# A change to a kernel

A Trainium2 kernel in raw Bass. Each change is traced through the code before it is run; then its result is given, and at the end why.

## The kernel

This version passes the check below. Parts that the changes do not touch are left out, as marked.

~~~python
from contextlib import ExitStack, contextmanager
import concourse.bass as bass
from concourse import mybir
P = 128
F32 = mybir.dt.float32
I32 = mybir.dt.int32
U32 = mybir.dt.uint32
ALU = mybir.AluOpType
ACT = mybir.ActivationFunctionType
AX_X = mybir.AxisListType.X
PE_ENGINE = mybir.EngineType.PE
DVE_ENGINE = mybir.EngineType.DVE
# ... lines 13 to 17 left out
QUAD = 32
# ... lines 19 to 23 left out
class HiddenSems:
    def __init__(self, tr, xt, h, act, lg):
        self.tr, self.xt, self.h, self.act, self.lg = tr, xt, h, act, lg
class RouteSems(HiddenSems):
    def __init__(self, xn, tr, xt, h, act, lg, st, flat, ranks, ranks_sb, mask, tiles, dest):
        super().__init__(tr, xt, h, act, lg)
        self.xn, self.st = xn, st
        self.flat, self.ranks, self.ranks_sb, self.mask, self.tiles, self.dest = flat, ranks, ranks_sb, mask, tiles, dest
# ... lines 32 to 35 left out
def build(nc, x, adj_t, bias_io, gate_w, gate_b, w1, b1, wg, bg, wd, bd, g0_w, g0_b, g1_w, g1_b, wih_t, whh_t, bih, bhh,
          router_t, up_t, down_t, out):
    TOK, D = x.shape
    NTILE = TOK // P
    N = adj_t.shape[0]
    MC = N // P
    E = router_t.shape[1]
# ... lines 43 to 50 left out
    HALVES = 2
    NH = NTILE // HALVES
    NSLOT0 = NTILE + E
    PARTS = ((0, 3 * NH // 4), (3 * NH // 4, 3 * NH // 2), (3 * NH // 2, NTILE))
# ... lines 55 to 63 left out
    with ExitStack() as ctx:
# ... lines 65 to 82 left out
        xt = [sb(f"xt{u}", [P, 8 * P]) for u in range(2)]
        ident = sb("ident", [P, P])
        before = sb("before", [P, P])
        ones = sb("ones", [P, P])
# ... lines 87 to 124 left out
        LG = sb("LG", [P, NTILE, E])
# ... lines 126 to 133 left out
        bank = [ctx.enter_context(nc.psum_tensor(f"bank{i}", [P, BANK], F32)) for i in range(8)]
        def view(region, at, *shape):
# ... lines 136 to 139 left out
            v = region[:, at:at + n]
# ... lines 141 to 178 left out
        LATE = NA // HALVES
# ... lines 180 to 200 left out
        def route_sems(tag, hidden):
            return RouteSems(*(None if n in ("hidden", "gelu") and not hidden else sem(f"{tag}_{n}") for n in (
                "normed", "transposed", "copied", "hidden", "gelu", "logits", "staged",
                "softmax", "ranks", "ranks_copied", "mask", "tiles", "places")))
        rb, rd = route_sems("b1", True), route_sems("d1", False)
# ... lines 206 to 211 stand in the diff
        class RouteSpace:
            def __init__(self, region, at, region2=None, at2=0, nt=NH):
                n = E * nt
                if region2 is None:
                    region2, at2 = region, at + 4 * n
                self.oh = [view(region, at + k * n, E, nt) for k in range(2)]
                self.mask, self.tot = (view(region, at + k * n, E, nt) for k in (2, 3))
                self.cum, self.rank, self.w1, self.w2 = (view(region2, at2 + k * n, E, nt) for k in range(4))
                self.tables = region[:, at:at + 4 * n]
# ... lines 221 to 231 left out
        te = sb("te", [P, HALVES * NSLOT0])
        te1 = te[:, 0:NS]
        assert NS <= HALVES * NSLOT0
        def by_token(v):
            return v.rearrange("p e t -> p (e t)").rearrange("p (t e) -> p t e", e=E)
        def flat(v):
            return v.rearrange("p e t -> p (e t)")
# ... lines 239 to 241 left out
        b2_tr, b2_xt, b2_h, b2_act, b2_y, b2_yo = (sem("b2_" + n) for n in "tr xt h act y yo".split())
# ... lines 243 to 248 left out
        CHOICE_TURNS = {PARTS[0][1] // 8: 0, PARTS[1][1] // 8: 1}
# ... lines 250 to 260 left out
        l_x, l_g, l_act, l_ig, l_fc, l_c, l_tc, l_h = (sem("l_" + n) for n in "x g act ig fc c tc h".split())
        gb = [[view(R2, WK + (u * GATES + k) * BANK, BANK) for k in range(GATES)] for u in range(2)]
        cst = [view(R3, u * BANK, BANK) for u in range(2)]
        tcs = [view(R3, (2 + u) * BANK, BANK) for u in range(2)]
        hst = [view(R3, (4 + u) * BANK, BANK) for u in range(2)]
# ... lines 266 to 277 stand in the diff
        ROWS_ON_ACT = 44
        d2_in = [sem("d2_in0"), sem("d2_in1")]
        d2_tr, d2_xt, d2_h, d2_silu, d2_m, d2_y, d2_yo = (
            sem("d2_" + n) for n in "tr xt h silu m y yo".split())
        d2_up_in = [sem(f"d2_up_in{j}") for j in range(8)]
        d2_meta, d2_meta_step = sem("d2_meta"), sem("d2_meta_step")
# ... lines 284 to 295 left out
        both = [view(R1, t0 % NH * 2 * D, n, 2, D) for t0, n in D3_BLOCKS]
# ... lines 297 to 318 left out
        for step in lstm_steps:
            gates_before.append(gates_before[-1] + len(gates_of(step[1])))
            sums_before.append(sums_before[-1] + (step[1] > 0))
# ... lines 322 to 338 left out
        def run_pairs(eng, first, end, body):
            at = first
            if at % 2:
                body(at, at // 2, 1)
                at += 1
            n = (end - at) // 2
            with eng.Fori(0, n) as h:
                for j in range(2):
                    body(2 * h + (at + j), h + at // 2, j)
            if (end - at) % 2:
# ... lines 349 to 352 left out
        def turns(eng, half, body):
            straight = 1 if half == 0 else 0
            if straight:
                body(0, 0)
            with eng.Fori(0, NGH // 2 - straight) as h:
                h0 = h + straight
# ... lines 359 to 365 stand in the diff
        def _(sp):
            for g in range(NX):
                sp.dma_start(X[:, 8 * g:8 * g + 8, :],
                             x.rearrange("(t p) d -> p t d", p=P)[:, 8 * g:8 * g + 8, :]).then_inc(x_in[g], 16)
                if g == 0:
# ... lines 371 to 378 left out
            for rows in (sorted_in, expert_in):
                zv = rows.rearrange("(p n) d -> p (n d)", p=P)
# ... lines 381 to 383 left out
            def rows_of(rows, g, n):
                return rows[bass.ds(g * (n * P), n * P), :].rearrange("(t p) d -> p t d", p=P)
# ... lines 386 to 418 left out
            def d2_weights(g, first=0, end=8):
                at = slot_of(8 * g)
                _, er = nc.values_load_multi_w_load_instructions(
                    tile_e[0:1, at + first:at + end], engines=[SP_ENGINE], min_val=0, max_val=E - 1,
                    skip_runtime_bounds_check_because="clamped to the last expert where it is computed")
                for j in range(first, end):
                    if g > 0:
                        sp.wait_ge(d2_h, 8 * g - 7 + j)
                    elif j == 4:
                        sp.wait_ge(l_g, HALVES * gates_before[NL])
# ... lines 429 to 446 left out
            sp.wait_ge(rd.tiles, 1)
# ... lines 448 to 452 left out
            for g in range(1, ND2):
                if g + 1 < ND2 and g + 1 not in READY:
                    d2_load(g + 1)
                if g == READY[0]:
                    sp.wait_ge(rd.tiles, 2)
                elif g == READY[1]:
                    sp.wait_ge(rd.tiles, 3)
                if g == ND2 - 2:
# ... lines 461 to 468 left out
                if g == ND2 - 1:
# ... lines 470 to 476 left out
        def _(pool):
            def step(ins):
# ... lines 479 to 482 left out
            step(pool.memset(ident[:, :], 0.0))
            step(pool.affine_select(out=ident[:, :], in_=ident[:, :], compare_op=ALU.not_equal, fill=1.0, base=0,
# ... lines 485 to 488 left out
            step(pool.memset(ones[:, :], 1.0))
            step(pool.affine_select(out=before[:, :], in_=ones[:, :], compare_op=ALU.is_gt, fill=0.0, base=0,
# ... lines 491 to 499 left out
            def ln_finish(lo, hi, negated, done):
# ... lines 501 to 505 left out
                step(pool.tensor_tensor(v, ve, vo, ALU.add))
                pool.tensor_scalar(MEAN[:, lo:hi], s, 0.5, None, ALU.mult)
                pool.tensor_scalar(v, v, 1.0 / D, LN_EPS, ALU.mult, ALU.add)
                step(pool.tensor_scalar(d, d, 0.5, None, ALU.mult))
                step(pool.tensor_tensor(d, d, d, ALU.mult))
                step(pool.tensor_tensor(v, v, d, ALU.add))
                step(pool.tensor_scalar(guess, v.bitcast(I32), -0.5, float(RSQRT_MAGIC), ALU.mult, ALU.add))
                y = guess.bitcast(F32)
                for i in range(3):
                    step(pool.tensor_tensor(t, y, y, ALU.mult))
                    step(pool.tensor_tensor(t, t, v, ALU.mult))
                    step(pool.tensor_scalar(t, t, -0.5, 1.5, ALU.mult, ALU.add))
                    ins = pool.tensor_tensor(RSTD[:, lo:hi], y, t, ALU.mult)
                    if i < 2 or negated:
                        step(ins)
                    y = RSTD[:, lo:hi]
                if negated:
                    step(pool.tensor_tensor(t, MEAN[:, lo:hi], RSTD[:, lo:hi], ALU.mult))
# ... lines 524 to 540 left out
            def pause():
                step(pool.memset(pause_p[:, :], 0.0))
            def scatter_b(b):
                pool.wait_ge(rb.dest, b + 1)
# ... lines 545 to 547 left out
                for t in range(lo, hi):
                    i = t - lo
                    if b == 0:
                        pool.wait_ge(rb.h, KH * NG // 2 + 7 + 3 * i // 4)
                    elif b == 1 and i < 10:
                        pool.wait_ge(rb.h, KH * NG - 9 + i)
                    elif b == 1:
# ... lines 555 to 561 left out
            def scatter_d():
                pool.wait_ge(rd.dest, 1)
# ... lines 564 to 570 left out
            def gather(lo, hi, done):
# ... lines 572 to 576 left out
                for t in range(lo, hi):
# ... lines 578 to 580 left out
                    elif i < 3 * NGH:
# ... lines 582 to 588 left out
            def rows_home(i):
                pool.wait_ge(d2_yo, i + 1)
# ... lines 591 to 601 left out
            def rows_in(b):
                pool.wait_ge(rd.dest, b + 1)
                lo, hi = BATCHES[b]
                for i in range(2 * (hi - lo)):
                    t, k = lo + i // 2, i % 2
                    pool.wait_ge(d2_h, IN_AT[b - 1] + 5 * i // 8)
# ... lines 608 to 613 left out
            for i in range(HOME_FIRST):
                if i in LN_AT:
                    t_finish(1, LN_AT.index(i), NGH // 2)
                rows_home(i)
            rows_in(1)
            for i in range(HOME_FIRST, HOME_MORE):
                rows_home(i)
            rows_in(2)
            for i in range(HOME_MORE, 8 * ND2):
                pool.wait_ge(d2_h, min(HOME_REST + 5 * (i - HOME_MORE) // 8, 8 * ND2))
                rows_home(i)
        @block.scalar
        def _(act):
            def copy_xt(r, g, u):
                act.wait_ge(r.tr, g + 1)
                act.activation(xt[u][:, 0:BANK], bank[u][:, :], ACT.Copy).then_inc(r.xt, 1)
# ... lines 630 to 635 left out
            def z_copy(g):
                if g >= 2:
                    act.wait_ge(z_z, g - 1)
                for h in range(2):
                    act.wait_ge(z_tr, 2 * g + h + 1)
                    act.activation(zt[g % 2][:, h * BANK:(h + 1) * BANK], bank[h][:, :], ACT.Copy).then_inc(z_xt, 1)
            def z_part_copy(i):
# ... lines 643 to 646 left out
                rows = 2 * QUAD * (end - first)
                act.activation(zp[0:rows, :], bank[6][0:rows, :], ACT.Copy).then_inc(z_pc, 1)
# ... lines 649 to 652 left out
            def a_gated(g, first, end):
# ... lines 654 to 657 left out
                for j in range(first, end):
                    t = 8 * g + j % 8
                    if j < 8:
                        ins = act.activation(q2[:, j, :], bias_sb[:, j % MC, 1, :], ACT.Copy, scale=sg[:, t, 1:2])
                    else:
                        ins = act.activation(q3[:, j - 8, :], XN[:, t, :], ACT.Copy, scale=sg[:, t, 2:3])
                    if j == 7:
                        ins.then_inc(a_c2, 1)
                    elif j == 15:
                        ins.then_inc(a_c3, 1)
            act.wait_ge(const_ready, 1)
            act.activation(GT[:, 0:1], ones[:, 0:1], ACT.Gelu)
# ... lines 670 to 687 left out
            def b1_copy(b):
                act.wait_ge(rb.tr, b + 1)
                act.activation(xt[b // 2 % 2][:, b % 2 * BANK:(b % 2 + 1) * BANK], bank[b % 2][:, :], ACT.Copy).then_inc(rb.xt, 1)
            def b1_gelu(b, c):
                act.wait_ge(rb.h, KH * b + c + 1)
                if c == 0 and b >= 2:
                    act.wait_ge(b1_part, b - 1)
                act.activation(Ht[b % 2][:, c, :], bank[2 + c % 2][:, :], ACT.Gelu, bias=b1_sb[:, c:c + 1]).then_inc(rb.act, 1)
            def b1_part_copy(b):
                act.wait_ge(b1_part, b + 1)
# ... lines 698 to 709 stand in the diff
                act.activation(w.exps, w.exps, ACT.Exp).then_inc(r.flat, 1)
            b1_copy(0)
            b1_copy(1)
            for p in range(NA):
                g = p + 2
                for c in range(KH):
# ... lines 716 to 720 left out
                    if c == (0 if p in CHOICE_TURNS else 2) and p > 0:
                        b1_part_copy(2 * p - 1)
                for c in range(KH):
# ... lines 724 to 727 left out
                        a_gated(g, 14, 16)
                    if p < 2 and c == 1:
                        z_part_copy(3 + p)
                    if c == 1:
                        b1_part_copy(2 * p)
# ... lines 733 to 739 stand in the diff
                    route_exp(0, rb, CHOICE_TURNS[p])
            b1_part_copy(NG - 1)
            copy_xt(r2, 0, 0)
            def hidden_body(r):
                def body(g, k, u, first, last):
                    for c in range(KH):
                        act.wait_ge(r.h, KH * g + c + 1)
                        if c == 0 and not known_below(g, 2):
                            act.wait_ge(r.lg, g - 1)
                        act.activation(Ht[u][:, c, :], bank[2 + c][:, :], ACT.Gelu, bias=b1_sb[:, c:c + 1]).then_inc(r.act, 1)
# ... lines 750 to 756 stand in the diff
            def r_copy(half, g, source):
                n = half * NGH + g
                act.wait_ge(rd.tr, n + 1)
                if g >= 2:
                    act.wait_ge(rd.lg, n - 1)
                act.activation(r_cols[half][g % 2], source[:, :], ACT.Copy).then_inc(rd.xt, 1)
            def g_mixed(half, i):
# ... lines 764 to 767 left out
                act.activation(axt[i % 2], bank[0][:, :], ACT.Copy).then_inc(c1_axc, 1)
# ... lines 769 to 790 left out
            for half in range(HALVES):
                act.wait_ge(b3_x, (half + 1) * NH)
                g_act(half)
                for n, (p, t, s, w0, cw) in enumerate(lstm_steps):
# ... lines 795 to 799 left out
                        act.wait_ge(l_g, gates0 + gates_before[n] + i + 1)
                        act.activation(gb[s][k][:, 0:c], bank[4 * s + k][:, 0:c], funcs[k],
                                       bias=lb_sb[:, (p - 1) * GATES + k:(p - 1) * GATES + k + 1]).then_inc(l_act, 1)
                    act.wait_ge(l_c, steps0 + n + 1)
                    act.activation(tcs[s][:, 0:c], cst[s][:, 0:c], ACT.Tanh).then_inc(l_tc, 1)
# ... lines 805 to 811 stand in the diff
                if g >= 2:
                    act.wait_ge(d2_h, 8 * (g - 1))
                act.activation(xt[g % 2][:, h * BANK:(h + 1) * BANK], bank[0][:, :], ACT.Copy).then_inc(d2_xt, 1)
            def rows_out(i):
                act.wait_ge(d2_y, i + 1)
                act.wait_ge(d2_meta, i // 8 + 1)
                act.activation(yd[i // 8][:, i % 8, :], bank[6 + i % 2][:, 0:D], ACT.Copy,
                               scale=slot_gate[:, i:i + 1]).then_inc(d2_yo, 1)
            def r_norm(g):
                act.wait_ge(t_rstd, NGH // 2 + 1 + g // (NGH // 2))
                if g == 0:
                    act.wait_ge(s_scat[1][0], 32 * NH)
                for t in range(4 * g, 4 * g + 4):
                    q = NH + t
                    ins = act.activation(XR[:, t, 0:D], X[:, q, :], ACT.Identity, scale=RSTD[:, q:q + 1],
                                         bias=NMR[:, q:q + 1])
                ins.then_inc(rd.xn, 1)
            def d2_act(i):
                g, j = i // 8, i % 8
                if i in R_AT:
                    r_copy(1, R_AT[i], bank[1])
                act.wait_ge(d2_h, i + 1)
                if i >= 2:
                    act.wait_ge(d2_m, i - 1)
                act.activation(sl[j % 2][0:HC, :], bank[2 + 2 * (j % 2)][0:HC, 0:KU * P], ACT.Silu).then_inc(d2_silu, 1)
                if j == 2 and g > 0:
                    d2_rows(g, 1)
                if j == 6 and g + 1 < ND2:
                    d2_rows(g + 1, 0)
                if 2 <= i < ROWS_ON_ACT + 2:
                    rows_out(i - 2)
                if i in XN_ACT_AT:
                    r_norm(XN_ACT_AT[i])
# ... lines 845 to 852 stand in the diff
                d2_act(i)
        @block.tensor
        def _(pe):
            def load_experts(first, n):
                _, r = nc.values_load_multi_w_load_instructions(
# ... lines 858 to 862 left out
            for m in range(MC):
                mm = pe.matmul(bank[3][:, 0:N], ones[:, :], adj_sb[:, m, :], start=(m == 0), stop=(m == MC - 1))
            mm.then_inc(row_sums, 1)
            def z_transposes(g):
                for h in range(2):
# ... lines 868 to 873 left out
                    if g >= 4:
                        pe.wait_ge(rb.xt, 2 * ((g - 4) // 2) + h + 1)
# ... lines 876 to 889 left out
            def z_gates(i):
                first, end = GATE_BATCHES[i]
                rows = 2 * QUAD * (end - first)
# ... lines 893 to 895 left out
                for j in range(4):
                    tr = pe.transpose(bank[7][:, j * P:j * P + rows], zp[0:rows, j * P:(j + 1) * P], ident[0:rows, 0:rows])
# ... lines 898 to 927 left out
            def transposes4(g, u, r, rows, ready):
                pe.wait_ge(*ready)
                if not known_below(g, 2):
                    pe.wait_ge(r.xt, g - 1)
                for j in range(4):
                    tr = pe.transpose(bank[u][:, j * P:(j + 1) * P], rows[u][:, j, :], ident[:, :])
                tr.then_inc(r.tr, 1)
            def hidden(r, g, u):
                pe.wait_ge(r.xt, g + 1)
                for c in range(KH):
                    if not known_below(g, 1):
# ... lines 939 to 950 stand in the diff
                if b >= 2:
                    pe.wait_ge(rb.xt, b - 1)
                for j in range(4):
                    tr = pe.transpose(bank[b % 2][:, j * P:(j + 1) * P], XN[:, 4 * b + j, :], ident[:, :])
                tr.then_inc(rb.tr, 1)
            def b1_up(b, c):
                n = KH * b + c
                if c == 0:
                    pe.wait_ge(rb.xt, b + 1)
                if n >= 2:
                    pe.wait_ge(rb.act, n - 1)
                pe.matmul(bank[2 + c % 2][:, :], w1_sb[:, c * P:(c + 1) * P], xt[b // 2 % 2][:, b % 2 * BANK:(b % 2 + 1) * BANK],
                          start=True, stop=True).then_inc(rb.h, 1)
            def b1_partial(b):
# ... lines 965 to 968 left out
                for c in range(KH):
                    pe.wait_ge(rb.act, KH * b + c + 1)
# ... lines 971 to 973 left out
            def b1_logits(b):
                pe.wait_ge(b1_part_sb, b + 1)
                if b > 0:
                    pe.wait_ge(rb.st, b)
# ... lines 978 to 981 left out
                tr.then_inc(rb.lg, 1)
# ... lines 983 to 986 left out
            for p in range(NA):
                b = 2 * p
                b1_up(b, 0)
                if p in CHOICE_TURNS:
# ... lines 991 to 994 left out
                if p in CHOICE_TURNS:
# ... lines 996 to 1001 left out
                if p > 0 and p not in CHOICE_TURNS:
                    b1_partial(b - 1)
                b1_up(b, 3)
                if p > 0 and p not in CHOICE_TURNS:
# ... lines 1006 to 1014 left out
                b1_up(b + 1, 1)
                b1_partial(b)
                if p < 2:
                    if p > 0:
                        pe.wait_ge(rb.st, b)
# ... lines 1020 to 1026 stand in the diff
                if p in CHOICE_TURNS:
                    pe.wait_ge(rb.ranks_sb, CHOICE_TURNS[p] + 1)
                if p + 1 < NA:
                    b1_transposes(b + 3)
                b1_logits(b)
            b1_partial(NG - 1)
            b1_logits(NG - 1)
            pe.wait_ge(rb.xt, NG)
            pe.wait_ge(a_mul, NA)
            pe.wait_ge(rb.st, NG)
            pe.wait_ge(w_in, W_ALL)
            transposes4(0, 0, r2, xs, (b2_in[0], 16))
            def b2_pe(g, k, u, first, last):
                hidden(r2, g, u)
                if first:
                    pe.wait_ge(rb.tiles, 2)
# ... lines 1043 to 1049 stand in the diff
                    pe.wait_ge(rb.tiles, 3)
                er = load_experts(4 * g, 4)
                if not known_below(g, 2):
                    pe.wait_ge(b2_yo, g - 1)
                for c in range(KH):
                    pe.wait_ge(b2_act, KH * g + c + 1)
# ... lines 1056 to 1061 left out
            def t_transposes(half, g, target):
                if g == 0:
                    pe.wait_ge(l_h, (half + 1) * NL)
                for j in range(4):
                    tr = pe.transpose(target[:, j * P:(j + 1) * P],
                                      Fb[half][:, MC * g + j // MC, j % MC * P:(j % MC + 1) * P], ident[:, :])
                tr.then_inc(t_tr, 1)
            def r_transposes(half, g, target):
                if half == 0:
                    pe.wait_ge(rd.xn, g + 1)
                elif g in XN_DVE_AT.values():
                    pe.wait_ge(rd_xn_dve, list(XN_DVE_AT.values()).index(g) + 1)
                else:
                    pe.wait_ge(rd.xn, NGH + list(XN_ACT_AT.values()).index(g) + 1)
                for j in range(4):
                    tr = pe.transpose(target[:, j * P:(j + 1) * P], XR[:, 4 * g + j, 0:D], ident[:, :])
                tr.then_inc(rd.tr, 1)
            def r_logits(half, g, target, at):
                pe.wait_ge(rd.xt, half * NGH + g + 1)
                for j in range(4):
                    mm = pe.matmul(target[:, at + j * E:at + (j + 1) * E], r_cols[half][g % 2][:, j * P:(j + 1) * P],
                                   rt_sb[:, :], start=True, stop=True)
                mm.then_inc(rd.lg, 1)
# ... lines 1085 to 1119 left out
            for half in range(HALVES):
                if half > 0:
                    pe.wait_ge(l_act, gates_before[NL - 1])
                for i in range(NGH + 3):
# ... lines 1124 to 1138 left out
                    if half > 0 and i >= 3 and i % 2 == 1:
                        if i >= 5:
                            pe.wait_ge(rd.xt, i - 3)
                        r_transposes(0, i - 3, bank[5])
                        r_transposes(0, i - 2, bank[6])
                    if half > 0 and i >= 4 and i % 2 == 0:
                        if i >= 6:
                            pe.wait_ge(rd.st, i - 4)
                        r_logits(0, i - 4, bank[7], 0)
                        r_logits(0, i - 3, bank[7], 4 * E)
# ... lines 1149 to 1152 left out
                for n, (p, t, s, w0, cw) in enumerate(lstm_steps):
                    c = cw * GH
                    steps0, gates0 = half * NL, half * gates_before[NL]
                    xin = nodes_of(half, p, t, w0, cw)
                    if n >= 2:
                        pe.wait_ge(l_act, gates0 + gates_before[n - 1])
                    if half > 0 and n == 1:
                        pe.wait_ge(t_x, NGH)
# ... lines 1161 to 1167 stand in the diff
                        pe.wait_ge(l_h, steps0 + inputs_done(n))
                    for k in gates_of(t):
                        mm = pe.matmul(bank[4 * s + k][:, 0:c].rearrange("p (w b) -> p w b", b=GH),
                                       wih_sb[:, p - 1, k * P:(k + 1) * P], xin, start=True, stop=(t == 0))
                        if t == 0:
                            mm.then_inc(l_g, 1)
# ... lines 1174 to 1178 left out
            def d2_transposes(g, h):
                pe.wait_ge(d2_in[g % 2], 16 * (g // 2 + 1))
                if 2 * g + h > 0:
                    pe.wait_ge(d2_xt, 2 * g + h)
                for j in range(4):
                    tr = pe.transpose(bank[0][:, j * P:(j + 1) * P], xe[g % 2][:, 4 * h + j, 0:D], ident[:, :])
                tr.then_inc(d2_tr, 1)
            def d2_up(i, j, u, g, straight):
                pe.wait_ge(d2_xt, 2 * g + j // 4 + 1)
# ... lines 1188 to 1190 left out
                for part in range(2):
                    for c in range(KU):
                        mm = pe.matmul(bank[2 + 2 * (j % 2) + part][0:HC, c * P:(c + 1) * P],
                                       wst[j][:, part * UP + c * HC:part * UP + (c + 1) * HC],
                                       xt[u][:, j * P:(j + 1) * P], start=True, stop=True)
                mm.then_inc(d2_h, 1)
            def d2_down(i, j, expert, straight):
                pe.wait_ge(d2_m, i + 1)
                if not straight:
                    pe.wait_ge(d2_yo, i - 1)
# ... lines 1201 to 1204 left out
                mm.then_inc(d2_y, 1)
            def d2_pe(i):
                g, j = i // 8, i % 8
                if i - 2 == 8 * READY[0]:
                    pe.wait_ge(rd.tiles, 2)
                if i - 2 == 8 * (READY[1] + 1):
                    pe.wait_ge(rd.tiles, 3)
                if i >= 2:
                    er = load_experts(slot_of(i - 2), 1)
                if i in R_AT:
# ... lines 1215 to 1224 stand in the diff
                    d2_transposes(g, 1)
                if j == 6 and g + 1 < ND2:
                    d2_transposes(g + 1, 0)
# ... lines 1228 to 1239 stand in the diff
            pe.wait_ge(rd.tiles, 1)
            pe.wait_ge(up_in, 16 * KU)
            t_transposes(1, 0, bank[1])
            d2_transposes(0, 0)
            d2_transposes(0, 1)
            for i in range(8 * ND2):
                d2_pe(i)
            er = load_experts(slot_of(8 * ND2 - 2), 2)
            for j in (6, 7):
                d2_down(8 * (ND2 - 1) + j, j, er[j - 6], False)
        @block.vector
        def _(dve):
# ... lines 1252 to 1300 left out
            def a_bias(g):
                dve.wait_ge(z_us, batch_of(g, GATE_BATCHES) + 1)
                dve.wait_ge(a_c2, g + 1)
                for j in range(8):
                    ins = dve.scalar_tensor_tensor(t1[:, j, :], bias_sb[:, j % MC, 0, :], sg[:, 8 * g + j, 0:1], q2[:, j, :],
                                                   ALU.mult, ALU.add)
                ins.then_inc(a_qs, 1)
            def a_sum(g):
                dve.wait_ge(a_mixed, MC * g + MC)
                dve.wait_ge(a_qs, g + 1)
                for j in range(8):
                    ins = dve.scalar_tensor_tensor(t1[:, j, :], bank[4 + j % MC][:, j // MC * D:(j // MC + 1) * D],
# ... lines 1313 to 1325 left out
            def b1_norm(g):
# ... lines 1327 to 1331 left out
                norm_tiles(8 * g, 8 * g + 8, rb.xn)
            def b1_store(b):
                dve.wait_ge(rb.lg, b + 1)
                rows = LG[:, 4 * b:4 * b + 4, :]
                dve.tensor_reduce(rows, bank[7][:, :].rearrange("p (j c q) -> p j q c", c=KH, q=QUAD)[:, :, 0:E, :],
                                  AX_X, ALU.add).then_inc(b1_sum, 1)
                dve.wait_ge(b1_sum, b + 1)
                dve.tensor_tensor(rows, rows, bcast(bg_sb[:, :], 1, 4), ALU.add).then_inc(rb.st, 1)
# ... lines 1340 to 1372 left out
            def t_add(half, g, source):
# ... lines 1374 to 1376 left out
                dve.tensor_tensor(xv, source[:, :].rearrange("p (a b) -> p a b", b=P), xv, ALU.add).then_inc(t_x, 1)
# ... lines 1378 to 1394 left out
            def r_store(half, g, n, source):
                dve.wait_ge(rd.lg, half * NGH + g + n)
                t = half * NH + 4 * g
                dve.tensor_copy(LG[:, t:t + 4 * n, :],
                                source[:, 0:4 * n * E].rearrange("p (j e) -> p j e", e=E)).then_inc(rd.st, n)
            class Places:
                def __init__(self, layer, b, r, K, tiles, staged):
                    self.w, self.b, self.r, self.K = space[layer, b], b, r, K
# ... lines 1403 to 1408 left out
                def scores(self):
                    w, r = self.w, self.r
                    lg, top = LG[:, self.lo:self.hi, :], self.wt(0)
                    dve.wait_ge(r.st, self.staged)
                    L(dve.tensor_reduce(top, lg, AX_X, ALU.max))
                    dve.tensor_tensor(by_token(w.exps), lg, bcast(top, 2, E), ALU.subtract).then_inc(r.flat, 1)
                def second(self):
                    w = self.w
                    L(dve.scalar_tensor_tensor(w.cum, w.oh[0], -3e38, LG[:, self.lo:self.hi, :].rearrange("p t e -> p e t"),
                                               ALU.mult, ALU.add))
                    L(dve.tensor_reduce(self.wt(0), w.cum.rearrange("p e t -> p t e"), AX_X, ALU.max))
                def keys(self, k):
                    w = self.w
                    lg_e = LG[:, self.lo:self.hi, :].rearrange("p t e -> p e t") if k == 0 else w.cum
                    L(dve.tensor_tensor(w.oh[k], lg_e, bcast(self.wt(0), 1, E), ALU.is_equal))
                    L(dve.tensor_tensor(w.oh[k], w.oh[k], bcast(rank_e[:, :], 2, self.nt), ALU.mult))
                def chosen(self, k):
# ... lines 1426 to 1430 left out
                    if k == self.K - 1:
                        if self.K == 2:
                            ins = dve.tensor_tensor(w.mask, w.oh[0], w.oh[1], ALU.add)
# ... lines 1434 to 1440 left out
                def weights(self, part):
                    w, lo, hi = self.w, self.lo, self.hi
                    ex = by_token(w.exps)
                    den, p1, e1, p2 = (self.wt(i) for i in range(4))
                    if part == 0:
                        dve.wait_ge(self.r.flat, 2 * self.b + 2)
                        L(dve.tensor_reduce(den, ex, AX_X, ALU.add))
                        L(dve.reciprocal(p1, den))
                        if self.K == 1:
                            L(dve.tensor_copy(GT[:, lo:hi], p1))
                        else:
                            L(dve.tensor_tensor(w.w1, w.oh[1], ex.rearrange("p t e -> p e t"), ALU.mult))
                            L(dve.tensor_reduce(p2, w.w1.rearrange("p e t -> p t e"), AX_X, ALU.add))
                    elif part == 1:
                        L(dve.tensor_tensor(p2, p2, p1, ALU.mult))
                        L(dve.scalar_tensor_tensor(den, p1, TOPK_EPS, p2, ALU.add, ALU.add))
                        L(dve.reciprocal(den, den))
                        L(dve.tensor_tensor(p1, p1, den, ALU.mult))
                        L(dve.tensor_tensor(p2, p2, den, ALU.mult))
                    else:
                        meta = self.rows_in
                        L(dve.tensor_copy(meta[:, :, D], p1))
                        L(dve.tensor_tensor(meta[:, :, D + 1], p2, p1, ALU.subtract))
                        L(dve.tensor_copy(meta[:, :, D + 2], e1))
                        L(dve.tensor_copy(meta[:, :, D + 3], pair_row[:, lo:hi]))
                def rows(self, k):
                    w = self.w
                    L(dve.tensor_tensor(w.w2, w.oh[k], w.w1, ALU.mult))
                    L(dve.tensor_reduce(dest_f[:, k, 0:self.nt], w.w2.rearrange("p e t -> p t e"), AX_X, ALU.add))
                    if k == self.K - 1:
                        dve.tensor_copy(dest_i[:, 0:self.K, self.lo:self.hi],
                                        dest_f[:, 0:self.K, 0:self.nt]).then_inc(self.r.dest, 1)
            class OpenPlaces(Places):
                def __init__(self, layer, b, r, K, tiles, staged, open_row, te, table_of, most, known, skip):
                    super().__init__(layer, b, r, K, tiles, staged)
                    self.open_row, self.te, self.table_of, self.most = open_row, te, table_of, most
                    self.known, self.skip = known, skip
                def counts(self, part):
# ... lines 1479 to 1482 left out
                    if part == 0:
                        dve.wait_ge(self.r.ranks_sb, b + 1)
                        L(dve.tensor_tensor_scan(flat(w.cum), ones_row[:, 0:E * nt], flat(w.tot), 0.0, ALU.mult, ALU.add))
                        L(dve.tensor_tensor(start, w.cum[:, :, 0], w.tot[:, :, 0], ALU.subtract))
# ... lines 1487 to 1494 left out
                    elif part == 1:
# ... lines 1496 to 1505 left out
                        elif b == 1:
# ... lines 1507 to 1515 left out
                    elif b == 0:
# ... lines 1517 to 1519 left out
                    elif b == 1:
# ... lines 1521 to 1529 left out
                        if skip:
                            rows = float(P * skip[1])
# ... lines 1532 to 1534 left out
                            L(dve.scalar_tensor_tensor(high, base, rows, high, ALU.mult, ALU.add))
                            L(dve.tensor_scalar(high, high, -rows, None, ALU.add))
# ... lines 1537 to 1544 left out
                def places(self):
                    w, nt = self.w, self.nt
                    low, high, edge, edge2, high2 = (small[:, i, :] for i in (4, 5, 6, 10, 11))
                    L(dve.tensor_tensor(w.w1, w.cum, w.tot, ALU.subtract))
                    L(dve.tensor_tensor(w.w1, w.rank, w.w1, ALU.add))
# ... lines 1550 to 1570 left out
                def table(self):
# ... lines 1572 to 1576 left out
                    if b == 0:
                        dve.memset(te[:, m0:m1], float(E))
                        L(dve.memset(te[:, m1:m2], 2.0 * E))
                        at = self.table_of(m2)
                        L(dve.tensor_copy(tile_e[:, at:at + E], iota_s[:, 0:E]))
                    rows = slice(first, known)
                    for _ in range((0, 1, 3)[b]):
                        more = slot_k[:, rows]
                        L(dve.tensor_scalar(more, te[:, rows], float(E), -float(E), ALU.is_ge, ALU.mult))
                        L(dve.tensor_tensor(te[:, rows], te[:, rows], more, ALU.add))
                    if b == 2:
                        L(dve.tensor_scalar(te[:, rows], te[:, rows], float(E - 1), None, ALU.min))
                    at = self.table_of(first)
                    dve.tensor_copy(tile_e[:, at:at + known - first], te[:, rows]).then_inc(self.r.tiles, 1)
# ... lines 1591 to 1595 left out
            assert NH <= NL - 3 and HALVES == 2
            in_b = [OpenPlaces(0, b, rb, 1, tiles, tiles[1] // 4, open_row_b[:, :], te[:, 0:NTILE], table_b,
# ... lines 1598 to 1600 left out
            in_d = [OpenPlaces(1, b, rd, 2, tiles, tiles[1] // 4, open_row[:, :], te1, table_d,
# ... lines 1602 to 1604 left out
            for p in range(NA):
                if p > 0:
                    b1_store(2 * p - 2)
                if p in CHOICE_TURNS:
                    b1_store(2 * p - 1)
                    in_b[CHOICE_TURNS[p]].begin()
                if p == NA - 1:
                    for part in range(3):
                        in_b[1].counts(part)
# ... lines 1614 to 1621 left out
                if p > 1 and p not in CHOICE_TURNS:
                    b1_store(2 * p - 1)
                if p == NA - 1:
                    in_b[1].places()
                    in_b[1].rows(0)
# ... lines 1627 to 1633 left out
                if p - 1 in CHOICE_TURNS and CHOICE_TURNS[p - 1] == 0:
                    for part in range(3):
                        in_b[0].counts(part)
                    in_b[0].places()
                    in_b[0].rows(0)
                if p - 2 in CHOICE_TURNS and CHOICE_TURNS[p - 2] == 0:
                    in_b[0].weights(0)
                    in_b[0].table()
            b1_store(NG - 2)
            in_b[1].weights(0)
            in_b[1].table()
            b1_store(NG - 1)
# ... lines 1646 to 1669 left out
            def b2_dve(g, k, u, first, last):
# ... lines 1671 to 1679 left out
                for j in range(4):
                    ins = dve.tensor_tensor(yb[u][:, j, :], bank[6 + u][:, j * P:(j + 1) * P],
# ... lines 1682 to 1689 left out
            in_b[2].counts(0)
            in_b[2].counts(1)
            in_b[2].places()
            in_b[2].rows(0)
            in_b[2].weights(0)
# ... lines 1695 to 1711 left out
            for half in range(HALVES):
                for i in range(NGH + 3):
# ... lines 1714 to 1717 left out
                    if half > 0 and i >= 3 and i % 2 == 1:
                        r_norm(0, i - 3, rd.xn)
                        r_norm(0, i - 2, rd.xn)
# ... lines 1721 to 1731 left out
                    if half > 0 and i >= 4 and i % 2 == 0:
                        r_store(0, i - 4, 2, bank[7])
                for u in range(2):
                    dve.wait_ge(b2_out[u], 16 * (NB2 // 2))
                for n, (p, t, s, w0, cw) in enumerate(lstm_steps):
# ... lines 1737 to 1770 left out
                    if half > 0 and n == 8:
                        in_d[0].weights(0)
                    if half > 0 and n == 9:
                        in_d[0].weights(1)
                        in_d[0].weights(2)
                    if half > 0 and n == 10:
                        for part in range(3):
                            in_d[0].counts(part)
                    if half > 0 and n == 11:
                        in_d[0].places()
                        in_d[0].rows(0)
                    if half > 0 and n == 12:
                        in_d[0].rows(1)
# ... lines 1784 to 1790 left out
            def d2_rows_out(i):
                g, j = i // 8, i % 8
                dve.wait_ge(d2_y, i + 1)
                if j == 0 and g >= RING:
                    dve.wait_ge(d2_out[g % RING], 128 * (g // RING))
                dve.tensor_scalar(yd[g % RING][:, j, :], bank[6 + j % 2][:, 0:D], slot_gate[:, i:i + 1], None,
                                  ALU.mult).then_inc(d2_yo, 1)
            def d2_slots(g, part):
                u, at = g % 2, slot_of(8 * g)
                cols = slice(8 * g, 8 * g + 8)
                row = xe[u]
                if part == 0:
                    dve.wait_ge(d2_in[u], 16 * (g // 2 + 1))
                    dve.tensor_tensor(slot_k[:, cols], row[:, :, D + 2],
                                      te1[:, at:at + 8],
                                      ALU.not_equal).then_inc(d2_meta_step, 1)
                elif part == 1:
# ... lines 1808 to 1810 left out
                elif part == 2:
# ... lines 1812 to 1822 left out
            def d2_route(p, step):
                if step == 0:
                    p.scores()
                    p.keys(0)
                elif step == 1:
                    p.chosen(0)
# ... lines 1829 to 1847 stand in the diff
            for g in range(ND2):
                dve.wait_ge(d2_meta, g + 1)
                for j in range(8):
                    i = 8 * g + j
                    if i == 0:
                        t_add(1, 0, bank[1])
                    dve.wait_ge(d2_silu, i + 1)
                    if i >= 2:
                        dve.wait_ge(d2_y, i - 1)
                    dve.tensor_tensor(hm[j % 2][0:HC, :], sl[j % 2][0:HC, :], bank[3 + 2 * (j % 2)][0:HC, 0:KU * P],
# ... lines 1858 to 1865 stand in the diff
                        d2_rows_out(i - 2)
                    if i == 0:
                        t_stats(1, 0)
                    if i in T_AT:
                        t_stats(1, T_AT[i])
# ... lines 1871 to 1877 stand in the diff
                    if 8 * ND2 - i in D3_ADDS:
                        n = D3_ADDS.index(8 * ND2 - i)
                        d3_add(n // 2, n % 2)
            for i in (8 * ND2 - 2, 8 * ND2 - 1):
                d2_rows_out(i)
# ... lines 1883 to 1885 left out
def layouts(i):
# ... lines 1887 to 1889 left out
    E, H, C = i["L1_ffn_w1"].shape
    S, G4, Dh = i["L1_gnn_Wih"].shape
# ... lines 1892 to 1910 left out
def kernel(**inputs):
# ... lines 1912 to 1915 left out
    arrays = layouts({name: np.asarray(a) for name, a in inputs.items()})
    nc = bacc.Bacc("TRN2", target_bir_lowering=False, num_devices=1)
    aps = [nc.dram_tensor(name, a.shape, mybir.dt.from_np(a.dtype), kind="ExternalInput").ap()
           for name, a in arrays.items()]
# ... lines 1920 to 1923 left out
~~~

## The check

Each version is built for the chip and then run in the instruction-level simulator with its race detector on. The run must end, and the outputs must be finite and agree with the reference within bounds. A version can fail by a data race, a semaphore race, a deadlock, NaN or inf, wrong values, a read of memory that it has not written, or a refusal by the build. The simulator fills memory that was never written with NaN and refuses most reads of bytes that still belong to an earlier tile.

## Change 1, to the kernel above

~~~diff
--- before.py
+++ after.py
@@ -206,6 +206,7 @@
         rd_xn_dve = sem("d1_normed_dve")
         b1_part, b1_part_sb, b1_sum = sem("b1_partial"), sem("b1_partial_sb"), sem("b1_summed")
         NG = NTILE // 4
+        NGH = NG // HALVES
         Ht = [view(R2, u * KH * BANK, KH, BANK) for u in range(2)]
         EH = E * NH
         part_sb = [view(R2, 2 * KH * BANK + 8 * EH + u * BANK, BANK) for u in range(2)]
@@ -266,12 +267,17 @@
         t_tr, t_x, t_ln, t_rstd = (sem("t_" + n) for n in "transposed added stats rstd".split())
         r_cols = [[b[:, u * BANK:(u + 1) * BANK] for u in range(2)]
                   for b in (xt[1], xn[1][:, :, :].rearrange("p t d -> p (t d)"))]
-        T_AT = {1: 1, 2: 2, 4: 3, 6: 4, 7: 5, 8: 6, 10: 7}
-        XN_ACT_AT = {9: 0, 11: 2, 17: 4, 19: 5, 21: 6, 23: 7}
-        XN_DVE_AT = {9: 1, 11: 3}
-        R_AT = {12: 0, 13: 1, 14: 2, 15: 3, 22: 4, 24: 5, 25: 6, 26: 7}
-        ROUTE_AT = {1: 16, 2: 30}
-        HOME_FIRST, LN_AT, IN_AT, HOME_MORE, HOME_REST = 24, (2, 7), (28, 52), 29, 72
+        T_AT = {1: 1, 2: 2, 3: 3, 4: 4, 5: 5, 6: 6, 7: 7}
+        XN_ACT_AT = {7: 0, 9: 2, 15: 7}
+        XN_DVE_AT = {8: 1, 10: 3, 12: 4, 13: 5, 14: 6}
+        R_AT = {10: 0, 11: 1, 12: 2, 13: 3, 16: 4, 17: 5, 18: 6, 19: 7}
+        LG_AT = {i + 1: g for i, g in R_AT.items()}
+        STORE_AT = {15: 0, 21: NGH // 2}
+        ROUTE_AT = {1: 15, 2: 29}
+        RANK_STEP, RANK_COPY_STEP = 4, 5
+        HOME_FIRST, LN_AT, IN_AT, HOME_MORE, HOME_REST = 24, (2, 6), (26, 48), 29, 68
+        r_lg = bank[6][:, P:P + NGH * 4 * E]
+        r_rank = bank[7][:, P:P + E * NH]
         ND2 = NS // 8
         D3_GROUPS = (READY[1] + 1, 3 * NH // 8 + 1, ND2)
         D3_ADDS = (12, 10, 8, 7, 6, 5, 4, 3)
@@ -359,7 +365,6 @@
                 body(2 * h + (2 * straight + half * NGH), h0)
         def known_below(g, n):
             return isinstance(g, int) and g < n
-        NGH = NG // HALVES
         NXH = NX // HALVES
         ZEROS0, ZEROS = 16 * (NSLOT0 * D // ZW), 16 * (NSLOT0 * D // ZW + -(-NS * DR // ZW))
         @block.sync
@@ -698,12 +703,12 @@
                 if b >= 2:
                     act.wait_ge(rb.lg, b - 1)
                 act.activation(part_sb[b % 2], bank[6][:, :], ACT.Copy).then_inc(b1_part_sb, 1)
-            def route_copies(layer, r, b, source=1):
+            def route_copies(layer, r, b, source):
                 w = space[layer, b]
                 n = flat(w.rank).shape[1]
                 act.wait_ge(r.ranks, b + 1)
-                act.activation(flat(w.rank), bank[source][:, 0:n], ACT.Copy)
-                act.activation(flat(w.tot), bank[source][:, n:2 * n], ACT.Copy).then_inc(r.ranks_sb, 1)
+                act.activation(flat(w.rank), source[:, 0:n], ACT.Copy)
+                act.activation(flat(w.tot), source[:, n:2 * n], ACT.Copy).then_inc(r.ranks_sb, 1)
             def route_exp(layer, r, half):
                 w = space[layer, half]
                 act.wait_ge(r.flat, 2 * half + 1)
@@ -733,7 +738,7 @@
                     if c == 2 and p < 2:
                         z_tanh(3 + p)
                     if c == 2 and p in CHOICE_TURNS:
-                        route_copies(0, rb, CHOICE_TURNS[p])
+                        route_copies(0, rb, CHOICE_TURNS[p], bank[1])
                     if c >= 2 and p + 1 < NA:
                         b1_copy(2 * p + c)
                 if p in CHOICE_TURNS:
@@ -750,7 +755,7 @@
                     if not last:
                         copy_xt(r, g + 1, 1 - u)
                     if first:
-                        route_copies(0, rb, 2, 7)
+                        route_copies(0, rb, 2, bank[7])
                         route_exp(0, rb, 2)
                 return body
             sweep(act, 0, NB2, hidden_body(r2))
@@ -805,7 +810,7 @@
                     if half > 0 and n == 7:
                         route_exp(1, rd, 0)
                     if half > 0 and n == 8:
-                        route_copies(1, rd, 0)
+                        route_copies(1, rd, 0, bank[1])
                 act.wait_ge(l_h, (half + 1) * NL)
             def d2_rows(g, h):
                 act.wait_ge(d2_tr, 2 * g + h + 1)
@@ -845,8 +850,8 @@
                 for b, at in ROUTE_AT.items():
                     if i == at + 2:
                         route_exp(1, rd, b)
-                    if i == at + 5:
-                        route_copies(1, rd, b)
+                    if i == at + RANK_COPY_STEP:
+                        route_copies(1, rd, b, r_rank)
             d2_rows(0, 0)
             d2_rows(0, 1)
             for i in range(8 * ND2):
@@ -939,12 +944,12 @@
                         pe.wait_ge(r.act, KH * (g - 1) + c + 1)
                     pe.matmul(bank[2 + c][:, :], w1_sb[:, c * P:(c + 1) * P], xt[u][:, 0:BANK],
                               start=True, stop=True).then_inc(r.h, 1)
-            def rank(layer, r, b, target=1):
+            def rank(layer, r, b, target):
                 m = flat(space[layer, b].mask)
                 n = m.shape[1]
                 pe.wait_ge(r.mask, b + 1)
-                pe.matmul(bank[target][:, 0:n], before[:, :], m, start=True, stop=True)
-                pe.matmul(bank[target][:, n:2 * n], ones[:, :], m, start=True, stop=True).then_inc(r.ranks, 1)
+                pe.matmul(target[:, 0:n], before[:, :], m, start=True, stop=True)
+                pe.matmul(target[:, n:2 * n], ones[:, :], m, start=True, stop=True).then_inc(r.ranks, 1)
             def b1_transposes(b):
                 pe.wait_ge(rb.xn, b // 2 + 1)
                 pe.wait_ge(z_xt, min(8 + 4 * (b // 2), 2 * NA) - 1 + b % 2)
@@ -1020,7 +1025,7 @@
                     z_gates(3 + p)
                 b1_up(b + 1, 2)
                 if p in CHOICE_TURNS:
-                    rank(0, rb, CHOICE_TURNS[p])
+                    rank(0, rb, CHOICE_TURNS[p], bank[1])
                 if p + 1 < NA:
                     b1_transposes(b + 2)
                 b1_up(b + 1, 3)
@@ -1043,7 +1048,7 @@
                 if not last:
                     transposes4(g + 1, 1 - u, r2, xs, (b2_in[1 - u], 16 * (k + (1 if u == 0 else 2))))
                 if first:
-                    rank(0, rb, 2, 7)
+                    rank(0, rb, 2, bank[7])
                 elif known_below(g, 2):
                     pe.wait_ge(rb.ranks_sb, 3)
                 elif isinstance(g, int) and g == B2_READY[0] - 1:
@@ -1161,7 +1166,7 @@
                         pe.wait_ge(rd.xt, NGH)
                         pe.wait_ge(rd.st, NGH)
                     if half > 0 and n == 8:
-                        rank(1, rd, 0)
+                        rank(1, rd, 0, bank[1])
                     if half > 0 and n == 10:
                         pe.wait_ge(rd.ranks_sb, 1)
                     if t == 0 and inputs_done(n) > 0:
@@ -1215,10 +1220,8 @@
                     r = R_AT[i]
                     if r == 0:
                         pe.wait_ge(t_x, 2 * NGH)
-                    elif r == NGH // 2:
-                        pe.wait_ge(rd.ranks_sb, 2)
                     else:
-                        pe.wait_ge(rd.st, NGH + r)
+                        pe.wait_ge(rd.xt, NGH + r)
                     r_transposes(1, r, bank[1])
                 d2_up(i, j, g % 2, g, i < 2)
                 if j == 2 and g > 0:
@@ -1228,12 +1231,13 @@
                 if i in T_AT:
                     pe.wait_ge(t_x, NGH + T_AT[i])
                     t_transposes(1, T_AT[i], bank[1])
-                if i in R_AT:
-                    r_logits(1, R_AT[i], bank[1], 0)
+                if i in LG_AT:
+                    r_logits(1, LG_AT[i], r_lg, LG_AT[i] * 4 * E)
                 for b, at in ROUTE_AT.items():
-                    if i == at + 4:
-                        pe.wait_ge(rd.st, NGH + b * (NGH // 2))
-                        rank(1, rd, b)
+                    if i == at + RANK_STEP:
+                        if b == 2:
+                            pe.wait_ge(rd.ranks_sb, 2)
+                        rank(1, rd, b, r_rank)
                 if i >= 2:
                     d2_down(i - 2, j, er[0], i < 4)
             pe.wait_ge(l_act, HALVES * gates_before[NL])
@@ -1829,19 +1833,21 @@
                     p.second()
                 elif step == 2:
                     p.keys(1)
-                elif step == 3:
                     p.chosen(1)
-                elif step in (4, 5, 6):
-                    p.weights(step - 4)
-                elif step in (7, 8, 9):
-                    p.counts(step - 7)
-                elif step == 10:
+                elif step == 4:
+                    p.weights(0)
+                    p.weights(1)
+                elif step == 5:
+                    p.weights(2)
+                elif step in (6, 7, 8):
+                    p.counts(step - 6)
+                elif step == 9:
                     p.places()
-                elif step in (11, 12):
-                    p.rows(step - 11)
-                elif step == 13:
+                elif step in (10, 11):
+                    p.rows(step - 10)
+                elif step == 12:
                     p.table()
-                elif step == 14 and p.b == 1:
+                elif step == 13 and p.b == 1:
                     p.carries()
             for part in range(3):
                 d2_slots(0, part)
@@ -1858,8 +1864,8 @@
                                       ALU.mult).then_inc(d2_m, 1)
                     if i in T_AT:
                         t_add(1, T_AT[i], bank[1])
-                    if i in R_AT:
-                        r_store(1, R_AT[i], 1, bank[1])
+                    if i in STORE_AT:
+                        r_store(1, STORE_AT[i], NGH // 2, r_lg[:, STORE_AT[i] * 4 * E:])
                     if i == ROWS_ON_ACT + 2:
                         dve.wait_ge(d2_yo, ROWS_ON_ACT)
                     if i >= ROWS_ON_ACT + 2:
@@ -1871,7 +1877,7 @@
                     if i in XN_DVE_AT:
                         r_norm(1, XN_DVE_AT[i], rd_xn_dve)
                     for b, at in ROUTE_AT.items():
-                        if at <= i < at + 15:
+                        if at <= i < at + 14:
                             d2_route(in_d[b], i - at)
                     if 4 <= j < 7 and g + 1 < ND2:
                         d2_slots(g + 1, j - 4)
~~~

### Trace

1. The diff, hunk by hunk:
   - `NGH` is defined earlier; the later definition goes.
   - The schedules `T_AT`, `XN_ACT_AT`, `XN_DVE_AT`, `R_AT` and `ROUTE_AT` move. `LG_AT`, `STORE_AT` and the rank steps are new, as are the views `r_lg` (bank 6 from column P) and `r_rank` (bank 7 from column P).
   - `rank` and `route_copies` take a region, not a bank number. Callers pass `bank[1]`, `bank[7]` or `r_rank`.
   - The PE transposes of routing group r wait on `rd.xt`, not `rd.st`. Logits come one trip later, into `r_lg`.
   - `rank` for b=2 waits on `rd.ranks_sb`.
   - `d2_route` packs its steps into 14. `r_store` stores four groups at once.

2. Do names and shapes fit? `NG` stands just above the new `NGH`, and `bank` is built earlier. `R_AT` lists groups 0 to 7, so NGH is 8, NTILE 64 and NH 32. `r_lg` has 8·4·E columns, and `r_rank` E·32. A batch of 16 tiles needs 2n = 32E columns of `r_rank`. `STORE_AT` gives offsets 0 and 16E, each followed by 16E columns. The callers shown all pass a region. Shapes close, as far as the unprinted value of E lets them fit a 512-column bank.

3. Can the norms hang? Second-half DVE norms are groups 1, 3, 4, 5, 6 at trips 8, 10, 12, 13, 14; ACT has 0, 2, 7 at 7, 9, 15. PE needs group 0 at trip 10, 1 at 11, 2 at 12, 3 at 13, 4 to 7 at 16 to 19. Each producer trip is earlier. `t_transposes` at trip 7 waits for `t_x` 15, given by DVE trip 6. PE trip 10 waits for 16, given by `t_add` in DVE trip 7. The Pool's second finish stands before `rows_home(6)`, after `rows_home(5)`, which needs `d2_yo` 6 from ACT trip 7; `r_norm(0)` follows there and needs only the first finish. No cycle appears.

4. Is bank 1 still protected without `rd.st`? Group r is transposed after `pe.wait_ge(rd.xt, NGH + r)`, so ACT has copied group r-1 out. Logits no longer use bank 1. ACT refills `r_cols[1][g % 2]` only after `act.wait_ge(rd.lg, n - 1)`, which means group g-2 was multiplied: group 2 at trip 12 needs `rd.lg` 9, given by PE trip 11; group 4 at trip 16 needs 11, given by trip 13. The order holds.

5. Do the stores meet their counts? At DVE trip 15 the wait is 8+0+4 = 12, reached by group 3's logits in PE trip 14. At trip 21 it is 16, reached in PE trip 20. `rd.st` goes to 12, then 16. The store stands before `d2_route` in the body, so `scores()` at 15 and 29 finds its count. No hang.

6. Does the packed route keep its order? `keys(1)` and `chosen(1)` run at step 2, trip 17. PE ranks at trip 19, ACT copies at trip 20, and `counts(0)` at trip 21 waits for `ranks_sb`. `weights(0)` at trip 19 waits for `flat` 4, given by ACT at trip 17. Batch 2 ranks at trip 33 after `pe.wait_ge(rd.ranks_sb, 2)`. The call sequence is unchanged. Some bodies of `chosen` and `counts` are left out.

7. Who else uses banks 6 and 7 in this phase? `rows_out` reads `bank[6 + i % 2][:, 0:D]`, and its wait on `d2_y` marks it as the output of `d2_down(i)`, whose matmul lines are left out. Columns 0 to D-1 and P onward are disjoint if D is P, as the transposes to 128-column blocks require. Bytes therefore do not overlap. `start=True` of one group clears only written-bits, and no logits group accumulates over several matmuls, so the logits survive.

8. Are accesses to the bank as a whole ordered? The Trainium skill's PSUM page says two different engines on one bank and quadrant at once raise a collision, even at disjoint columns, reads included, and that the semaphore guard must be by bank and quadrant. Trip 11: PE runs `r_logits(1, 0, r_lg, 0)`, writing all partitions of bank 6. Its waits are `rd.xt` 9, incremented by `r_copy` at the start of ACT's `d2_act(10)`, `rd_xn_dve` 1 before that trip's `r_transposes`, and `d2_up`'s waits. Later in that same `d2_act(10)`, after the Silu, ACT runs `rows_out(8)`, reading bank 6. Could `d2_yo` hold PE back? The wait `pe.wait_ge(d2_yo, i - 1)` is in `d2_down`; PE trip 10 ran `d2_down(8)` with `d2_yo` 7, and trip 11's `d2_down(9)` comes after the logits. The read of row 8 gives `d2_yo` 9, which PE asks for only in `d2_down(10)`. The printed lines do not order the write and the read; part of `d2_up` is left out.

9. The DVE side: at trip 15 `r_store` reads `r_lg` in bank 6 after that body's `d2_m` 16. PE's trip 16 runs `d2_down(14)` into bank 6 after `d2_m` 15 and `d2_yo` 13, neither given by the store. In trip 17 PE writes `r_lg` for group 4 after `rd.xt` 13. The removed wait on `rd.st` would have named the store; nothing printed replaces it. ACT's `rows_out(14)` in trip 16 also reads bank 6 beside that DVE read.

10. Bank 7: ACT's `route_copies` at trip 20 reads `r_rank` twice. PE trip 21 runs `d2_down(19)` into bank 7 after `d2_m` 20 and `d2_yo` 18. Row 18 leaves in `rows_out(18)`, before the copies on ACT, so the copies are not covered. A third unordered pair of the same kind.

11. Weighing: counts, shapes, byte ranges and progress all close. What remains are several accesses by PE, ACT and DVE to banks 6 and 7 at disjoint columns, without a semaphore between them. First met is the logits write of trip 11 against the read of row 8. By the bank rule this is a conflict; a detector that compares bytes only would let it through, which leaves real room for a pass. The forecast is a PSUM bank conflict reported as a data race.

Verdict before the run: it fails with a data race (chance of passing: 42 in 100).

### Result

The version failed with a data race.

~~~text
PsumBankConflict: PSUM bank conflict (core 0): Activation READ(bank6) and the earlier PE WRITE(bank6) both use PSUM bank 6, partitions 0-31, and nothing orders them: the earlier instruction is PE instruction #1687 and engine Activation is only synchronized with PE instructions through #1675.
Prior Instruction I-9588 :  PE Matmult out=[dt.float32@bank6_set+136:[[512, 128], [1, 8]]] in=[dt.float32@sb_rt_sb_set:[[8, 128], [1, 8]], dt.float32@sb_xn1_set+128:[[1024, 128], [1, 128]]] start_tensor_calc=True stop_tensor_calc=True tile_size=(128, 128) tile_position=(0, 0) 
Current Instruction I-5618 : ACT Activation wait:S[d2_meta]>=2 out=[dt.float32@sb_R2_set+1024:[[8192, 128], [1, 128]]] in=[dt.float32@bank6_set:[[512, 128], [1, 128]], 0, dt.float32@sb_slot_gate_set+8:[[136, 128], [1, 1]], 0] func=ActivationFunctionType.Copy  update:S[d2_yo]++1
~~~

## Trying a fix

Step 8: PE #1687 writes `bank6` at +136 (group 0, second block), and ACT reads row 8 (`slot_gate+8`), synchronized only through #1675. PE must await earlier row reads; the pairs of steps 9 and 10 need `rd.st` and `rd.ranks_sb` before the next down.

~~~diff
--- before.py
+++ after.py
@@ -1233,4 +1233,5 @@
                     t_transposes(1, T_AT[i], bank[1])
                 if i in LG_AT:
+                    pe.wait_ge(d2_yo, i - 2)
                     r_logits(1, LG_AT[i], r_lg, LG_AT[i] * 4 * E)
                 for b, at in ROUTE_AT.items():
@@ -1238,6 +1239,12 @@
                         if b == 2:
                             pe.wait_ge(rd.ranks_sb, 2)
+                        pe.wait_ge(d2_yo, i - 3)
                         rank(1, rd, b, r_rank)
                 if i >= 2:
+                    if i - 1 in STORE_AT:
+                        pe.wait_ge(rd.st, NGH + STORE_AT[i - 1] + NGH // 2)
+                    for b, at in ROUTE_AT.items():
+                        if i == at + RANK_COPY_STEP + 1:
+                            pe.wait_ge(rd.ranks_sb, b + 1)
                     d2_down(i - 2, j, er[0], i < 4)
             pe.wait_ge(l_act, HALVES * gates_before[NL])
~~~

Logits at trip 11 wait for `d2_yo` 9, so row 8 has left bank 6. Ranks at 19 and 33 wait for 16 and 30. Downs at 16 and 22 follow stores 12 and 16, and those at 21 and 35 follow the rank copies. Every awaited event lies in an earlier trip, so no cycle appears. A fault in left-out buffer reuse under the moved schedule remains the main risk, smaller than the case for passing. Chance of passing: 77 in 100.

The patched version passed the check.

The run confirms that the added order frees the printed schedule of races and of deadlock; the patched version was not run on a chip. It cures the fault and keeps the batched stores. It orders slightly more than the bank needs: at even trips the logits also await row i-3, which lies in bank 7, where `i - 3` would do; at trip 19 the rank's wait for 16 adds nothing, since the logits of that trip already wait for 17. The older wait for `rd.ranks_sb` 2 is now redundant. "Before the next down" holds per bank: `d2_down(18)` needs no rank wait. No hunk was tested alone.

## Why change 1 failed

The rule is the one step 8 takes from the Trainium skill's PSUM page: order is owed per bank and quadrant, whichever columns are touched. Before the change, second-half logits and ranks used bank 1 under `rd.st` and `rd.ranks_sb`, and in this phase the printed lines put only down outputs in banks 6 and 7, ordered by `d2_y` and `d2_yo`.

On a chip. Overlapping accesses would collide, and colliding reads mostly return wrong data.

The trace in hindsight. The forecast was right, and step 8 decided it: its pair is the one reported.

In step 10 the `d2_yo` 18 that PE waits for is given by `rows_out(17)` in trip 19, while row 18 gives 19; the copies are still not covered.

Step 7 guessed D equal to P and step 2 left E open; the message's 128 and 8 columns settle both. The 16-tile batch in step 2 and the waits inside `d2_up` in step 8 rest on left-out lines. The result also answers step 11's doubt: the checker compares banks, not only bytes.

The further pairs of steps 9 and 10 are not in the message, so no run showed them alone. The patched version orders them with the waits for `rd.st` 12 and 16 and for `rd.ranks_sb` 2 and 3.

To carry over. When a change moves results into the spare columns of a PSUM bank that another engine still reads or writes, check that semaphores order the accesses of different engines to the same bank and quadrant, reads included; disjoint columns do not separate two engines.
